# A change to a kernel

A Trainium2 kernel in Tile for eight cores. Each change is traced through the code before it is run; then its result is given, and at the end why.

## The inputs

From the reference program:

~~~python
kernel_name = 'mk_cond_seq_d2_seqx_r2_e56039'
~~~

The reference program's inputs, by name, type and shape, before any split over the cores:

~~~text
x: bfloat16 [8, 1024, 512]
cond_1024: bfloat16 [8, 512]
L0_cond_Wqkv: bfloat16 [512, 1536]
L0_cond_bqkv: bfloat16 [1536]
L0_cond_Wproj: bfloat16 [512, 512]
L0_cond_bproj: bfloat16 [512]
L0_cond_W1: bfloat16 [512, 2048]
L0_cond_b1: bfloat16 [2048]
L0_cond_W2: bfloat16 [2048, 512]
L0_cond_b2: bfloat16 [512]
L0_cond_Wt: bfloat16 [512, 3072]
L0_cond_bt: bfloat16 [3072]
L0_cond_g1: bfloat16 [512]
L0_cond_be1: bfloat16 [512]
L0_cond_g2: bfloat16 [512]
L0_cond_be2: bfloat16 [512]
L1_cond_w_proj: bfloat16 [1024, 512]
L1_cond_b_proj: bfloat16 [1024]
L1_cond_rms_weight: bfloat16 [512]
~~~

## The kernel

This version passes the check below.

~~~python
from collections import deque
import concourse.bass as bass
from concourse import mybir
from concourse.masks import make_identity
BF = mybir.dt.bfloat16
F32 = mybir.dt.float32
ALU = mybir.AluOpType
ACT = mybir.ActivationFunctionType
AX = mybir.AxisListType
CHUNKS = [(0, 256), (256, 256), (512, 256), (768, 128), (896, 128)]
MAGIC = 12582912.0
EPS_Q = 1e-5
def input_shard_spec():
    return {
        "x": (("core_a", "core_b", "hbm"), None, None),
        "cond_1024": (("core_a", "core_b", "hbm"), None),
    }
def kernel(tc, ins, outs):
    nc = tc.nc
    out = outs[0]
    g = lambda n: ins["L0_cond_" + n]
    l1 = lambda n: ins["L1_cond_" + n]
    x_d = ins["x"][0]
    c_d = ins["cond_1024"]
    PE, SC, DV = mybir.EngineType.PE, mybir.EngineType.Activation, mybir.EngineType.DVE
    from contextlib import ExitStack
    es = ExitStack()
    with es:
        P = es.enter_context(tc.sbuf_pool(name="const", bufs=1))
        w2b = es.enter_context(tc.sbuf_pool(name="work2", bufs=2))
        w1b = es.enter_context(tc.sbuf_pool(name="work1", bufs=1))
        sm = es.enter_context(tc.sbuf_pool(name="small", bufs=4))
        U = es.enter_context(tc.sbuf_pool(name="union", bufs=1))
        KB = 1024
        O_WT, O_WQKV, O_HT, O_XB, O_XN, O_WPJ, O_WL = 0, 24 * KB, 36 * KB, 44 * KB, 52 * KB, 56 * KB, 60 * KB
        O_WQ = 68 * KB
        O_PT = 70 * KB
        def pt_tile():
            return U.tile([128, 2, 512], BF, name="pt", tag="pt", bufs=10, offset=O_PT)
        ps_s = es.enter_context(tc.psum_pool(name="ps_s", bufs=3))
        ps_o = es.enter_context(tc.psum_pool(name="ps_o", bufs=1))
        ps_d = es.enter_context(tc.psum_pool(name="ps_d", bufs=1))
        def stile():
            return ps_s.tile([128, 2, 512], F32, name="s", tag="s")
        rowc = P.tile([4, 128], BF, name="rowc")
        rows = P.tile([44, 128], BF, name="rows")
        rows2 = P.tile([36, 128], BF, name="rows2")
        R = {}
        def ld_rows(eng, tile_, base, name, ap, off, n):
            eng.dma_start(
                out=tile_[off : off + n, :], in_=ap.rearrange("(a p) -> a p", p=128)
            )
            R[name] = base + off
        xb = U.tile([128, 8, 512], BF, name="xb", offset=O_XB)
        x_t = x_d.rearrange("(t p) f -> p t f", p=128)
        wt = U.tile([128, 4, 3072], BF, name="wt", offset=O_WT)
        wt_t = g("Wt").rearrange("(k p) n -> p k n", p=128)
        wqkv = U.tile([128, 4, 1536], BF, name="wqkv", offset=O_WQKV)
        wqkv_t = g("Wqkv").rearrange("(k p) n -> p k n", p=128)
        nc.sync.dma_start(out=xb[:, 0:2, :], in_=x_t[:, 0:2, :])
        ld_rows(nc.scalar, rowc, 0, "c", c_d[0], 0, 4)
        ld_rows(nc.sync, rows, 4, "bt", g("bt"), 0, 24)
        nc.sync.dma_start(out=xb[:, 2:4, :], in_=x_t[:, 2:4, :])
        ld_rows(nc.sync, rows, 4, "g1", g("g1"), 24, 4)
        ld_rows(nc.sync, rows, 4, "be1", g("be1"), 28, 4)
        nc.sync.dma_start(out=wt[:, :, 0:1024], in_=wt_t[:, :, 0:1024])
        ld_rows(nc.sync, rows, 4, "bqkv", g("bqkv"), 32, 12)
        nc.sync.dma_start(out=wqkv[:, :, 0:1024], in_=wqkv_t[:, :, 0:1024])
        nc.sync.dma_start(out=xb[:, 4:6, :], in_=x_t[:, 4:6, :])
        nc.sync.dma_start(out=xb[:, 6:8, :], in_=x_t[:, 6:8, :])
        nc.sync.dma_start(out=wqkv[:, :, 1024:1536], in_=wqkv_t[:, :, 1024:1536])
        ld_rows(nc.sync, rows2, 48, "g2", g("g2"), 0, 4)
        ld_rows(nc.sync, rows2, 48, "be2", g("be2"), 4, 4)
        ld_rows(nc.sync, rows2, 48, "b1", g("b1"), 8, 16)
        ld_rows(nc.sync, rows2, 48, "bp1", l1("b_proj"), 24, 8)
        ld_rows(nc.sync, rows2, 48, "rmsw", l1("rms_weight"), 32, 4)
        nc.sync.dma_start(out=wt[:, :, 1024:2048], in_=wt_t[:, :, 1024:2048])
        nc.sync.dma_start(out=wt[:, :, 2048:3072], in_=wt_t[:, :, 2048:3072])
        wpj = U.tile([128, 4, 512], BF, name="wpj", offset=O_WPJ)
        nc.sync.dma_start(out=wpj[:], in_=g("Wproj").rearrange("(k p) n -> p k n", p=128))
        bcs = P.tile([128, 5, 512], BF, name="bcs")
        for i, ap in enumerate(
            [g("bt")[1024:1536], g("bt")[2560:3072], g("bproj"), g("b2"), c_d[0]]
        ):
            nc.sync.dma_start(out=bcs[:, i, :], in_=ap[0:512].partition_broadcast(128))
        wl = U.tile([128, 8, 512], BF, name="wl", offset=O_WL)
        nc.sync.dma_start(out=wl[:], in_=l1("w_proj").rearrange("(a p) n -> p a n", p=128))
        w1 = P.tile([128, 4, 2048], BF, name="w1")
        nc.sync.dma_start(out=w1[:], in_=g("W1").rearrange("(k p) n -> p k n", p=128))
        w2 = P.tile([128, 16, 512], BF, name="w2")
        nc.sync.dma_start(out=w2[:], in_=g("W2").rearrange("(k p) n -> p k n", p=128))
        idb = P.tile([128, 128], BF, name="idb")
        make_identity(nc, idb[:])
        idf = P.tile([128, 128], F32, name="idf")
        mhalf = P.tile([128, 8], F32, name="mhalf")
        nc.vector.memset(mhalf[:], -0.5)
        onesf = P.tile([128, 128], F32, name="onesf")
        nc.vector.memset(onesf[:], 1.0)
        vaug = P.tile([128, 8, 16, 33], BF, name="vaug")
        nc.vector.memset(vaug[:, :, :, 32:33], 1.0)
        with tc.manual_schedule(engines={PE, SC, DV}):
            cols = P.tile([128, 48], F32, name="cols")
            cols2 = P.tile([128, 36], F32, name="cols2")
            warm = U.tile([128, 512], BF, name="warm", offset=O_WQ)
            nc.vector.memset(warm[:], 0.0)
            wps_ = stile()
            def warmup(n):
                for _ in range(n):
                    nc.tensor.matmul(wps_[:, 0, :], warm[:, 0:128], warm[:], start=True, stop=True)
            mv0 = sm.tile([128, 4, 2], F32, name="mv0")
            def bn0(t):
                st = sm.tile([128, 6], F32, name="st", tag="st")
                nc.vector.bn_stats(st[:], xb[:, t, :])
                nc.vector.bn_aggr(mv0[:, t, :], st[:])
            warmup(6)
            bn0(0)
            tps = stile()
            rps = tps[:, 0, :].bitcast(BF)
            nc.tensor.transpose(rps[:, 0:4], rowc[:, :], idb[0:4, 0:4])
            nc.vector.tensor_copy(cols[:, 0:4], rps[:, 0:4])
            warmup(4)
            bn0(1)
            def col(n, i=0, m=1):
                r = R[n] + i
                return cols[:, r : r + m] if r < 48 else cols2[:, r - 48 : r - 48 + m]
            th = sm.tile([128, 4], F32, name="th")
            nc.scalar.activation(th[:], col("c", 0, 4), ACT.Tanh, scale=0.5)
            sc1 = sm.tile([128, 4], F32, name="sc1")
            nc.vector.tensor_scalar(sc1[:], th[:], 0.5, 0.5, op0=ALU.mult, op1=ALU.add)
            sc = P.tile([128, 4], BF, name="sc")
            nc.vector.tensor_tensor(sc[:], sc1[:], col("c", 0, 4), op=ALU.mult)
            scb = U.tile([128, 4, 128], BF, name="scb", offset=O_WQ + KB)
            bn0(2)
            bn0(3)
            nc.tensor.transpose(rps[:, 4:48], rows[:, :], idb[0:44, 0:44])
            warmup(6)
            def tp_cols(ps, js):
                for n, j in enumerate(js):
                    for k in range(4):
                        nc.tensor.matmul(
                            ps[:, n : n + 1],
                            wt[:, k, j * 128 : (j + 1) * 128],
                            sc[:, k : k + 1],
                            start=(k == 0),
                            stop=(k == 3),
                        )
            def mod_pre(j0, nm):
                if nm in bt1s:
                    return bt1s[nm]
                bt1 = P.tile([128, 4], F32, name="bt1" + nm)
                nc.vector.tensor_scalar(bt1[:], col("bt", j0 + 4, 4), 1.0, None, op0=ALU.add)
                bt1s[nm] = bt1
                return bt1
            bt1s = {}
            def mod_coef(ps, j0, gn, bn, nm):
                bt1 = mod_pre(j0, nm)
                s1 = sm.tile([128, 4], F32, name="s1" + nm)
                nc.vector.tensor_tensor(s1[:], ps[:, 4:8], bt1[:], op=ALU.add)
                sh = sm.tile([128, 4], F32, name="sh" + nm)
                nc.vector.tensor_tensor(sh[:], ps[:, 0:4], col("bt", j0, 4), op=ALU.add)
                a = P.tile([128, 4], F32, name="a" + nm)
                nc.vector.tensor_tensor(a[:], s1[:], col(gn, 0, 4), op=ALU.mult)
                b = P.tile([128, 4], F32, name="b" + nm)
                nc.vector.tensor_tensor(b[:], s1[:], col(bn, 0, 4), op=ALU.mult)
                nc.vector.tensor_tensor(b[:], b[:], sh[:], op=ALU.add)
                return a, b
            tp1 = stile()[:, 0, :]
            tp_cols(tp1, range(0, 8))
            tail_mode = [False]
            def ln_stats(srcs, nm):
                n = len(srcs)
                mv = sm.tile([128, 4, 2], F32, name="mv" + nm, tag="mv")
                for i, s in enumerate(srcs):
                    st = sm.tile([128, 6], F32, name="st", tag="st")
                    nc.vector.bn_stats(st[:], s)
                    nc.vector.bn_aggr(mv[:, i, :], st[:])
                ve = sm.tile([128, 4], F32, name="ve" + nm, tag="ve")
                nc.vector.tensor_scalar(ve[:, 0:n], mv[:, 0:n, 1], 1e-5, None, op0=ALU.add)
                rs = sm.tile([128, 4], F32, name="rs" + nm, tag="rs")
                nc.gpsimd.tensor_tensor(rs[:, 0:n], ve[:, 0:n], mhalf[:, 0:n], op=ALU.pow)
                return mv, rs
            hT = U.tile([128, 4, 1024], BF, name="hT", offset=O_HT)
            qT = [P.tile([128, 1024], BF, name=f"qT{j}") for j in range(4)]
            kT = [P.tile([128, 1024], BF, name=f"kT{j}") for j in range(4)]
            xns = {}
            def ln1_norm(G, pr):
                if pr == 0:
                    xns[G] = U.tile([128, 4, 512], BF, name=f"xn{G}", offset=O_XN)
                xn = xns[G]
                ts = [4 * G + 2 * pr, 4 * G + 2 * pr + 1]
                if G == 0:
                    mv, rs = mv0, rs0
                else:
                    mv, rs = ln_stats([xb[:, t, :] for t in ts], f"g{G}{pr}")
                o = 2 * pr if G == 0 else 0
                for i, t in enumerate(ts):
                    nc.vector.tensor_scalar(
                        xn[:, 2 * pr + i, :], xb[:, t, :], mv[:, o + i, 0:1], rs[:, o + i : o + i + 1],
                        op0=ALU.subtract, op1=ALU.mult,
                    )
            def ln1_tr2(G):
                xn = xns[G]
                pb = stile()[:].rearrange("p a b -> p (a b)").bitcast(BF)
                for k in range(4):
                    for i in range(4):
                        nc.tensor.transpose(
                            pb[:, k * 512 + i * 128 : k * 512 + (i + 1) * 128],
                            xn[:, i, k * 128 : (k + 1) * 128], idb[:],
                        )
                for k in range(4):
                    nc.vector.tensor_scalar(
                        hT[:, k, G * 512 : (G + 1) * 512], pb[:, k * 512 : (k + 1) * 512],
                        a1[:, k : k + 1], b1m[:, k : k + 1], op0=ALU.mult, op1=ALU.add,
                    )
            def ln1_tr(G):
                xn = xns[G]
                for kp in range(2):
                    s = stile()
                    for kk in range(2):
                        pb = s[:, kk, :].bitcast(BF)
                        for i in range(4):
                            nc.tensor.transpose(
                                pb[:, i * 128 : (i + 1) * 128],
                                xn[:, i, (kp * 2 + kk) * 128 : (kp * 2 + kk + 1) * 128], idb[:],
                            )
                    for kk in range(2):
                        k = kp * 2 + kk
                        pb = s[:, kk, :].bitcast(BF)
                        dst = hT[:, k, G * 512 : (G + 1) * 512]
                        if kk == 0:
                            nc.vector.tensor_scalar(
                                dst, pb[:, 0:512], a1[:, k : k + 1], b1m[:, k : k + 1],
                                op0=ALU.mult, op1=ALU.add,
                            )
                        else:
                            nc.scalar.activation(
                                dst, pb[:, 0:512], ACT.Identity,
                                bias=b1m[:, k : k + 1], scale=a1[:, k : k + 1],
                            )
            def dps():
                return ps_d.tile([128, 512], F32, name="d", tag="d")
            def qk_mm(ps, ft, G):
                for k in range(4):
                    nc.tensor.matmul(
                        ps, wqkv[:, k, ft * 128 : (ft + 1) * 128],
                        hT[:, k, G * 512 : (G + 1) * 512], start=(k == 0), stop=(k == 3),
                    )
            def qk_ev(dst, ps, ft, G, act=False):
                if act:
                    nc.scalar.activation(
                        dst[:, G * 512 : (G + 1) * 512], ps, ACT.Identity, bias=col("bqkv", ft)
                    )
                else:
                    nc.vector.tensor_scalar(
                        dst[:, G * 512 : (G + 1) * 512], ps, col("bqkv", ft), None, op0=ALU.add
                    )
            def qk_proj(dst, ft, G):
                ps = dps()[:]
                qk_mm(ps, ft, G)
                qk_ev(dst, ps, ft, G)
            def qk_pair(j, G, act=False):
                s = stile()
                qk_mm(s[:, 0, :], 4 + j, G)
                qk_mm(s[:, 1, :], j, G)
                qk_ev(kT[j], s[:, 0, :], 4 + j, G)
                qk_ev(qT[j], s[:, 1, :], j, G, act)
            def v_mm(ps, t):
                for k in range(4):
                    nc.tensor.matmul(
                        ps, hT[:, k, t * 128 : (t + 1) * 128], wqkv[:, k, 1024:1536],
                        start=(k == 0), stop=(k == 3),
                    )
            def v_ev(ps, t):
                nc.vector.tensor_copy(
                    vaug[:, t, :, 0:32], ps.rearrange("p (h d) -> p h d", d=32)
                )
            def v_proj(t):
                ps = dps()[:]
                v_mm(ps, t)
                v_ev(ps, t)
            def v_pair(t):
                s = stile()
                for i in range(2):
                    v_mm(s[:, i, :], t + i)
                for i in range(2):
                    v_ev(s[:, i, :], t + i)
            ve0 = sm.tile([128, 4], F32, name="ve0")
            nc.vector.tensor_scalar(ve0[:], mv0[:, :, 1], 1e-5, None, op0=ALU.add)
            rs0 = sm.tile([128, 4], F32, name="rs0")
            nc.gpsimd.tensor_tensor(rs0[:], ve0[:], mhalf[:, 0:4], op=ALU.pow)
            nc.vector.tensor_copy(cols[:, 4:48], rps[:, 4:48])
            mod_pre(0, "m1")
            nc.vector.tensor_copy(idf[:], idb[:])
            ln1_norm(0, 0)
            ln1_norm(0, 1)
            a1, b1m = mod_coef(tp1, 0, "g1", "be1", "m1")
            ln1_tr(0)
            qk_pair(0, 0, act=True)
            nc.vector.tensor_copy(scb[:], sc[:].unsqueeze(2).to_broadcast([128, 4, 128]))
            ln1_norm(1, 0)
            ln1_norm(1, 1)
        with tc.manual_schedule(engines={PE, SC}):
            xr = P.tile([128, 8, 512], F32, name="xr")
            rw = P.tile([128, 2, 512], F32, name="rw")
            wrow, srow = (rw[:, i, :] for i in range(2))
            gb = P.tile([128, 2, 512], BF, name="gb")
            gate1, gate2 = (gb[:, i, :] for i in range(2))
            r1 = P.tile([128, 2, 512], BF, name="r1")
            wps = P.tile([128, 4, 512], BF, name="wps")
            b1c = P.tile([128, 16], F32, name="b1c")
            w2s = w2
            a2b = {}
            def f_rows2():
                ps = dps()
                pb = ps[:].bitcast(BF)
                nc.tensor.transpose(pb[:, 0:36], rows2[0:36, :], idb[0:36, 0:36])
                nc.vector.tensor_copy(cols2[:], pb[:, 0:36])
            def f_mod2():
                ps = dps()
                tp_cols(ps, range(12, 20))
                a2, b2 = mod_coef(ps, 12, "g2", "be2", "m2")
                b2b = P.tile([128, 4], BF, name="b2b")
                nc.vector.tensor_copy(b2b[:], b2[:])
                a2b["a2"], a2b["b2b"] = a2, b2b
            def f_w1bias():
                ps = dps()
                for f in range(16):
                    for k in range(4):
                        nc.tensor.matmul(
                            ps[:, f : f + 1], w1[:, k, f * 128 : (f + 1) * 128],
                            a2b["b2b"][:, k : k + 1], start=(k == 0), stop=(k == 3),
                        )
                nc.vector.tensor_tensor(b1c[:], ps[:, 0:16], col("b1", 0, 16), op=ALU.add)
                for k in range(4):
                    nc.vector.tensor_scalar(
                        w1[:, k, :], w1[:, k, :], a2b["a2"][:, k : k + 1], None, op0=ALU.mult
                    )
            def f_gate(dst, c0, bi):
                def f():
                    ps = dps()
                    for k in range(4):
                        nc.tensor.matmul(
                            ps[:], scb[:, k, :], wt[:, k, c0 : c0 + 512],
                            start=(k == 0), stop=(k == 3),
                        )
                    nc.vector.tensor_tensor(dst, ps[:], bcs[:, bi, :], op=ALU.add)
                return f
            bvb = P.tile([128, 4, 128], BF, name="bvb")
            def f_bv():
                nc.vector.tensor_copy(
                    bvb[:], col("bqkv", 8, 4).unsqueeze(2).to_broadcast([128, 4, 128])
                )
                ps = dps()
                for k in range(4):
                    nc.tensor.matmul(
                        ps[:], bvb[:, k, :], wpj[:, k, :], start=(k == 0), stop=(k == 3)
                    )
                rt = w2b.tile([128, 512], BF, name="rt", tag="wq2")
                nc.vector.tensor_tensor(rt[:], ps[:], bcs[:, 2, :], op=ALU.add)
                nc.vector.tensor_tensor(r1[:, 0, :], rt[:], gate1, op=ALU.mult)
                for t in range(8):
                    f_xr(t)
                for k in range(4):
                    nc.vector.tensor_tensor(wps[:, k, :], wpj[:, k, :], gate1, op=ALU.mult)
                nc.gpsimd.tensor_tensor(r1[:, 1, :], bcs[:, 3, :], gate2, op=ALU.mult)
            def f_xr(t):
                nc.gpsimd.tensor_tensor(xr[:, t, :], xb[:, t, :], r1[:, 0, :], op=ALU.add)
            def f_w2s(k0):
                nc.vector.tensor_tensor(
                    w2s[:, k0 : k0 + 2, :], w2[:, k0 : k0 + 2, :],
                    gate2.unsqueeze(1).to_broadcast([128, 2, 512]), op=ALU.mult,
                )
            def f_w2p(k):
                nc.gpsimd.tensor_tensor(w2s[:, k, :], w2[:, k, :], gate2, op=ALU.mult)
            def f_l1_a():
                cb = bcs[:, 4, :]
                am = sm.tile([128, 1], F32, name="am")
                nc.vector.tensor_reduce(
                    am[:], cb, axis=AX.X, op=ALU.max, apply_absolute_value=True
                )
                nc.vector.tensor_scalar(am[:], am[:], EPS_Q, None, op0=ALU.max)
                ivs = P.tile([128, 1], F32, name="ivs")
                nc.vector.tensor_scalar(ivs[:], am[:], 1.0 / 127.0, None, op0=ALU.mult)
                scl = P.tile([128, 1], F32, name="scl")
                nc.vector.reciprocal(scl[:], am[:])
                nc.vector.tensor_scalar(scl[:], scl[:], 127.0, None, op0=ALU.mult)
                cf = w1b.tile([128, 512], F32, name="cf", tag="cbt")
                nc.vector.tensor_scalar(cf[:], cb, scl[:], MAGIC, op0=ALU.mult, op1=ALU.add)
                nc.vector.tensor_scalar(
                    cf[:], cf[:], MAGIC + 127.0, MAGIC - 128.0, op0=ALU.min, op1=ALU.max
                )
                cq = U.tile([128, 512], BF, name="cq", offset=O_WQ)
                nc.vector.tensor_scalar(cq[:], cf[:], -MAGIC, None, op0=ALU.add)
                rsum = P.tile([128, 8], F32, name="rsum")
                a2b["cq"], a2b["rsum"], a2b["ivs"] = cq, rsum, ivs
            def f_l1_s(a):
                nc.vector.tensor_reduce(
                    a2b["rsum"][:, a : a + 1], wl[:, a, :], axis=AX.X, op=ALU.add,
                    apply_absolute_value=True,
                )
            def f_l1_b():
                rs1 = sm.tile([128, 1], F32, name="rs1")
                nc.vector.tensor_reduce(rs1[:], a2b["rsum"][:], axis=AX.X, op=ALU.add)
                ps = dps()
                nc.tensor.matmul(ps[:, 0:1], onesf[:], rs1[:], start=True, stop=True)
                mean = P.tile([128, 1], F32, name="mean")
                nc.vector.tensor_scalar(
                    mean[:], ps[:, 0:1], 1.0 / (1024 * 512), EPS_Q, op0=ALU.mult, op1=ALU.max
                )
                hi = P.tile([128, 2], F32, name="hi")
                nc.vector.tensor_scalar(hi[:, 0:1], mean[:], 0.5, None, op0=ALU.mult)
                nc.vector.tensor_scalar(hi[:, 1:2], mean[:], -0.5, None, op0=ALU.mult)
                emb = P.tile([128, 2, 8], F32, name="emb2")
                a2b["emb2"], a2b["mean"], a2b["hi"] = emb, mean, hi
            def f_l1_q(a, i):
                t3 = w2b.tile([128, 512], BF, name="wq3", tag="wq3")
                nc.vector.scalar_tensor_tensor(
                    t3[:], wl[:, a, :], a2b["hi"][:, i : i + 1], a2b["cq"][:],
                    op0=ALU.is_lt if i else ALU.is_gt, op1=ALU.mult,
                    accum_out=a2b["emb2"][:, i, a : a + 1],
                )
            def f_l1_c():
                emb = P.tile([128, 8], F32, name="emb")
                a2b["emb"] = emb
                e2 = a2b["emb2"]
                nc.vector.tensor_tensor(emb[:], e2[:, 0, :], e2[:, 1, :], op=ALU.subtract)
                nc.vector.tensor_scalar(
                    emb[:], emb[:], a2b["mean"][:], a2b["ivs"][:], op0=ALU.mult, op1=ALU.mult
                )
                nc.vector.tensor_tensor(emb[:], emb[:], col("bp1", 0, 8), op=ALU.add)
                wc = P.tile([128, 4], F32, name="wc")
                nc.vector.tensor_scalar(wc[:], emb[:, 0:4], 1.0, None, op0=ALU.add)
                nc.vector.tensor_tensor(wc[:], wc[:], col("rmsw", 0, 4), op=ALU.mult)
                a2b["wc"] = wc
            def f_l1_d(which):
                src = a2b["wc"][:, 0:4] if which == 0 else a2b["emb"][:, 4:8]
                cbt = w1b.tile([128, 4, 128], F32, name="cbt", tag="cbt")
                nc.vector.tensor_copy(cbt[:], src.unsqueeze(2).to_broadcast([128, 4, 128]))
                ps = dps()
                for k in range(4):
                    nc.tensor.matmul(
                        ps[:, k * 128 : (k + 1) * 128], cbt[:, k, :], idf[:],
                        start=True, stop=True,
                    )
                nc.vector.tensor_copy(wrow if which == 0 else srow, ps[:])
            chains = []
            def qt_pair(j):
                s = stile()
                for i in range(2):
                    qk_mm(s[:, i, :], j + i, 1)
                for i in range(2):
                    qk_ev(qT[j + i], s[:, i, :], j + i, 1)
            pre = {
                0: lambda: v_pair(0),
                1: lambda: qk_pair(1, 0),
                2: lambda: ln1_tr2(1),
                3: lambda: v_pair(4),
                4: lambda: v_pair(6),
                5: lambda: qk_pair(2, 0),
                6: lambda: qk_pair(3, 0),
            }
            def l1_fin():
                f_l1_c()
                f_l1_d(0)
            at = {
                0: lambda: v_proj(2),
                1: lambda: v_proj(3),
                2: lambda: qk_proj(kT[0], 4, 1),
                3: lambda: qk_proj(kT[1], 5, 1),
                4: f_rows2,
                5: lambda: qk_proj(kT[2], 6, 1),
                6: lambda: qk_proj(kT[3], 7, 1),
                7: f_mod2,
                8: f_gate(gate1, 1024, 0),
                9: f_gate(gate2, 2560, 1),
                10: f_bv,
                11: f_w1bias,
                12: lambda: qk_proj(qT[0], 0, 1),
                13: lambda: qk_proj(qT[1], 1, 1),
                14: f_l1_b,
                15: lambda: qk_proj(qT[2], 2, 1),
                16: lambda: qk_proj(qT[3], 3, 1),
            }
            side = deque()
            side.append((4, f_l1_a))
            for a in range(8):
                side.append((5, lambda a=a: f_l1_s(a)))
            for k0 in range(0, 8, 2):
                side.append((12, lambda k0=k0: f_w2s(k0)))
            for a in range(8):
                for i in range(2):
                    side.append((15, lambda a=a, i=i: f_l1_q(a, i)))
            side.append((15, f_l1_c))
            poolq = deque(range(8, 16))
            cond2 = deque([lambda: f_l1_d(0), lambda: f_l1_d(1)])
            def run_need(p):
                if p in pre:
                    pre.pop(p)()
            def take_side(p):
                if side and p >= side[0][0]:
                    side.popleft()[1]()
            def slot(p):
                if p >= 11 and poolq:
                    f_w2p(poolq.popleft())
                if p in at:
                    at.pop(p)()
                    take_side(p)
                    return
                if p > 15 and not side and cond2:
                    cond2.popleft()()
                    return
                for ch in sorted(eligible(), key=lambda c: c["q"][0][0] not in ("ot", "proj", "h2")):
                    q = ch["q"]
                    if p >= mlp_from and q[0][0] != "burst" and p >= q[0][1] + ch["p"]:
                        q.popleft()[2]()
                        ch["p"] = p
                        take_side(p)
                        return
                for _ in range(3):
                    take_side(p)
            def eligible():
                r = []
                for i, ch in enumerate(chains):
                    if ch["q"] and (ch["small"] or not any(c["q"] for c in chains[:i])):
                        r.append(ch)
                return r
            def burst_chain(p):
                for ch in eligible():
                    if ch["q"][0][0] == "burst" and p >= ch["p"] + ch["q"][0][1] and p > w2_ready:
                        return ch
                return None
            def l1_done():
                while side:
                    side.popleft()[1]()
                while cond2:
                    cond2.popleft()()
            mlp_from, w2_ready = 18, 19
            ev_tiles = {}
            tail_cc = []
            def ev_tile(tk):
                return U.tile(
                    [128, 8, 512], BF, name=f"every_{tk}",
                    offset=O_PT + (tk - 6) * 8 * KB if tk >= 6 else O_WT + (tk % 2) * 8 * KB,
                )
            def send(cc, recv, dst, src):
                inc = cc.remote_dma_broadcast_einops(
                    dst[:], src[:], remote_sem=recv, repeat="R p f -> S p R f"
                )
                cc.wait_inc(recv, inc, acquire=[dst[:]])
            def bcast(dst, src):
                if tail_cc:
                    send(tail_cc[0], tail_cc.pop(1), dst, src)
                    return
                with tc.collective(
                    replica_groups=[list(range(8))], shared_outs=[dst[:]], sems=1
                ) as cc:
                    send(cc, cc.sems[0], dst, src)
            def mlp_chunk(ci, p0, last):
                q0, Q = CHUNKS[ci]
                nq = Q // 128
                on = on_tiles[ci]
                t0 = q0 // 128
                st = {"u": 0}
                small = Q == 128
                nsm = ci - (len(CHUNKS) - 2)
                x1 = U.tile(
                    [128, nq, 512], F32, name=f"x1_{ci}",
                    offset=O_HT + ((4 + 2 * nsm) * KB if small else 0),
                )
                o_x1b = (6, 4)[nsm] if small else (ci % 2) * 6
                x1b = U.tile([128, nq, 512], F32, name=f"x1b_{ci}", offset=O_XB + o_x1b * KB)
                onT = U.tile(
                    [128, 4, Q], BF, name=f"onT_{ci}", offset=O_WPJ + ((2 + nsm) * KB if small else 0)
                )
                if small:
                    o_s = (O_XN + 2 * KB, O_WT + 20 * KB)[nsm]
                    xn2 = U.tile([128, nq, 512], BF, name=f"xn2_{ci}", offset=o_s)
                    h2T = U.tile([128, 4, Q], BF, name=f"h2T_{ci}", offset=o_s + KB)
                    o_h = (O_WQKV + 8 * KB, O_WT + 16 * KB)[nsm]
                else:
                    xn2 = w1b.tile([128, 2, 512], BF, name="xn2", tag="xn2")
                    h2T = w1b.tile([128, 4, 256], BF, name="h2T", tag="h2T")
                    o_h = O_WQKV
                h1 = U.tile([128, 16, Q], BF, name=f"h1_{ci}", offset=o_h)
                gT = h1
                def f_ot():
                    ps = dps()
                    pb = ps[:].bitcast(BF)
                    for k in range(4):
                        for qs in range(nq):
                            nc.tensor.transpose(
                                pb[:, k * Q + qs * 128 : k * Q + (qs + 1) * 128],
                                on[:, qs, k * 128 : (k + 1) * 128], idb[:],
                            )
                    nc.vector.tensor_copy(
                        onT[:, :, 0:Q], pb[:, 0 : 4 * Q].rearrange("p (k q) -> p k q", k=4)
                    )
                def f_proj(qs):
                    ps = dps()
                    for k in range(4):
                        nc.tensor.matmul(
                            ps[:], onT[:, k, qs * 128 : (qs + 1) * 128], wps[:, k, :],
                            start=(k == 0), stop=(k == 3),
                        )
                    nc.vector.tensor_tensor(x1[:, qs, :], ps[:], xr[:, t0 + qs, :], op=ALU.add)
                    mv, rs = ln_stats([x1[:, qs, :]], f"c{ci}{qs}")
                    nc.vector.tensor_scalar(
                        xn2[:, qs, :], x1[:, qs, :], mv[:, 0, 0:1], rs[:, 0:1],
                        op0=ALU.subtract, op1=ALU.mult,
                    )
                def f_h2():
                    for i in range(nq):
                        (nc.vector if tail_mode[0] else nc.gpsimd).tensor_tensor(x1b[:, i, :], x1[:, i, :], r1[:, 1, :], op=ALU.add)
                    ps = dps()
                    pb = ps[:].bitcast(BF)
                    for k in range(4):
                        for i in range(nq):
                            nc.tensor.transpose(
                                pb[:, k * Q + i * 128 : k * Q + (i + 1) * 128],
                                xn2[:, i, k * 128 : (k + 1) * 128], idb[:],
                            )
                    nc.vector.tensor_copy(
                        h2T[:, :, 0:Q], pb[:, 0 : 4 * Q].rearrange("p (k q) -> p k q", k=4)
                    )
                fpu = 512 // Q
                def w1_mm(ps, u):
                    for i in range(fpu):
                        f = u * fpu + i
                        for k in range(4):
                            nc.tensor.matmul(
                                ps[:, i * Q : (i + 1) * Q], w1[:, k, f * 128 : (f + 1) * 128],
                                h2T[:, k, 0:Q], start=(k == 0), stop=(k == 3),
                            )
                def w1_ev(ps, u):
                    nc.vector.tensor_tensor(
                        h1[:, u * fpu : (u + 1) * fpu, 0:Q],
                        ps.rearrange("p (f q) -> p f q", q=Q),
                        b1c[:, u * fpu : (u + 1) * fpu].unsqueeze(2).to_broadcast([128, fpu, Q]),
                        op=ALU.add,
                    )
                def f_w1(u):
                    st["u"] = u + 1
                    ps = dps()[:]
                    w1_mm(ps, u)
                    w1_ev(ps, u)
                def w1_pair(u):
                    s = stile()
                    for i in range(2):
                        w1_mm(s[:, i, :], u + i)
                    for i in range(2):
                        w1_ev(s[:, i, :], u + i)
                nu = 16 // fpu
                half = nu - 2 if nu == 8 else nu // 2
                hf = half * fpu
                def f_gelu(hh):
                    fs = slice(hf, 16) if hh else slice(0, hf)
                    nc.scalar.activation(gT[:, fs, 0:Q], h1[:, fs, 0:Q], ACT.Gelu)
                def f_burst(qk_next):
                    f_gelu(0)
                    for u in range(half, nu, 2):
                        w1_pair(u)
                    f_gelu(1)
                    r = qk_next()
                    f_w2h(0, 0)
                    f_w2h(0, 1)
                    return r
                def f_w2h(qs, part):
                    if part == 0:
                        st["d"] = dps()[:]
                    for k in range(part * 8, part * 8 + 8):
                        nc.tensor.matmul(
                            st["d"], gT[:, k, qs * 128 : (qs + 1) * 128], w2s[:, k, :],
                            start=(k == 0), stop=(k == 15),
                        )
                    if part == 1:
                        st["n"] = qs + 1
                        f_fin([qs], st["d"])
                def t_gelu(u, n):
                    nc.scalar.activation(
                        gT[:, u * fpu : (u + n) * fpu, 0:Q], h1[:, u * fpu : (u + n) * fpu, 0:Q], ACT.Gelu
                    )
                def t_w1(u):
                    w1_pair(u)
                    t_gelu(u, 1)
                    t_gelu(u + 1, 1)
                def t_w1s(u):
                    f_w1(u)
                    t_gelu(u, 1)
                def t_w2(part):
                    if part == 0:
                        st["s"] = stile()
                    f_w2(part)
                def tail_items(q):
                    r = []
                    for it in q:
                        if it[0] == "ot":
                            r.append((it[2], 0.5, 0.9))
                        elif it[0] == "proj":
                            r.append((it[2], 1.1, 2.9))
                        elif it[0] == "h2":
                            r.append((it[2], 0.5, 0.9))
                        elif it[0] == "burst":
                            u = st["u"]
                            if u:
                                r.append((lambda u=u: t_gelu(0, u), 0.0, 0.0))
                            if u % 2:
                                r.append((lambda u=u: t_w1s(u), 1.1, 0.0))
                                u += 1
                            for v in range(u, nu, 2):
                                r.append((lambda v=v: t_w1(v), 2.2, 2.6 if v + 2 >= nu else 0.0))
                            for part in range(4):
                                r.append((lambda part=part: t_w2(part), 1.1 * nq, 0.0))
                            break
                        elif it[0] == "w2":
                            r.append((it[2], 2.1, 0.0))
                    return r
                def f_w2(part):
                    for qs in range(nq):
                        f_w2q(qs, part)
                    if part == 3:
                        f_fin(range(nq))
                def f_w2q(qs, part):
                    ps = st["s"][:, qs, :]
                    for k in range(part * 4, part * 4 + 4):
                        nc.tensor.matmul(
                            ps, gT[:, k, qs * 128 : (qs + 1) * 128], w2s[:, k, :],
                            start=(k == 0), stop=(k == 15),
                        )
                def f_fin(qr, dsrc=None):
                    if not last:
                        l1_done()
                    ms = sm.tile([128, 2], F32, name="ms", tag="ms")
                    x2s, ys = [], []
                    for n, qs in enumerate(qr):
                        tk = t0 + qs
                        x2 = U.tile([128, 512], F32, name=f"x2_{tk}", offset=O_WL + (tk % 2) * 2 * KB)
                        x2s.append(x2)
                        nc.vector.tensor_tensor(x2[:], st["s"][:, qs, :] if dsrc is None else dsrc, x1b[:, qs, :], op=ALU.add)
                    for n, qs in enumerate(qr):
                        jk = w2b.tile([128, 512], BF, name="jk", tag="jk")
                        nc.vector.scalar_tensor_tensor(
                            jk[:], x2s[n][:], 1.0 / 512.0, x2s[n][:], op0=ALU.mult, op1=ALU.mult,
                            accum_out=ms[:, n : n + 1],
                        )
                    nc.vector.tensor_scalar(ms[:, 0:len(qr)], ms[:, 0:len(qr)], 1e-6, None, op0=ALU.add)
                    inv = sm.tile([128, 2], F32, name="inv", tag="inv")
                    nc.gpsimd.tensor_tensor(inv[:, 0:len(qr)], ms[:, 0:len(qr)], mhalf[:, 0:len(qr)], op=ALU.pow)
                    for n, qs in enumerate(qr):
                        tk = t0 + qs
                        y = U.tile([128, 512], F32, name=f"y_{tk}", offset=O_WL + 4 * KB + (tk % 2) * 2 * KB)
                        ys.append(y)
                        nc.vector.scalar_tensor_tensor(
                            y[:], x2s[n][:], inv[:, n : n + 1], wrow, op0=ALU.mult, op1=ALU.mult
                        )
                    for n, qs in enumerate(qr):
                        tk = t0 + qs
                        yo = U.tile([128, 512], BF, name=f"yo_{tk}", offset=O_WQ + (tk % 2) * KB)
                        (nc.vector if tail_mode[0] else nc.gpsimd).tensor_tensor(
                            yo[:], ys[n][:], srow, op=ALU.add
                        )
                        every = ev_tiles.pop(tk) if tk in ev_tiles else ev_tile(tk)
                        bcast(every, yo)
                        nc.sync.dma_start(
                            out=out[:, tk * 128 : tk * 128 + 128, :].rearrange("r p f -> p r f"), in_=every[:]
                        )
                q = deque()
                q.append(("ot", p0 + 1, f_ot))
                for qs in range(nq):
                    q.append(("proj", 1, lambda qs=qs: f_proj(qs)))
                q.append(("h2", 3 if ci == 0 else 2, f_h2))
                for u in range(half):
                    q.append(("w1", 1, lambda u=u: f_w1(u)))
                q.append(("burst", 1, f_burst))
                for qs in range(1, nq):
                    for part in range(2):
                        q.append(("w2", 1, lambda qs=qs, part=part: f_w2h(qs, part)))
                chains.append({"q": q, "st": st, "t0": t0, "nq": nq, "ci": ci, "small": small, "p": 0, "tail": tail_items})
            periods = []
            for ci, (q0, Q) in enumerate(CHUNKS):
                kpb = max(1, 512 // Q)
                for j in range(4):
                    for kb in range(8 // kpb):
                        periods.append((ci, j, kb, kpb))
            av_order = list(periods)
            periods[2:8] = [periods[i] for i in (4, 5, 2, 3, 6, 7)]
            on_tiles = {}
            o_ps = {}
            SCALE = 32.0**-0.5
            def emit_qk(p):
                ci, j, kb, kpb = periods[p]
                q0, Q = CHUNKS[ci]
                res = [stile(), stile()]
                for i in range(kpb):
                    kt = kb * kpb + i
                    for h in range(4):
                        nc.tensor.matmul(
                            res[h // 2][:, h % 2, i * Q : (i + 1) * Q],
                            kT[j][32 * h : 32 * h + 32, kt * 128 : (kt + 1) * 128],
                            qT[j][32 * h : 32 * h + 32, q0 : q0 + Q],
                            start=True, stop=True,
                        )
                return res
            def emit_exp(p, ss):
                ci, j, kb, kpb = periods[p]
                q0, Q = CHUNKS[ci]
                W = Q * kpb
                res = []
                for s in ss:
                    pt = pt_tile()
                    nc.scalar.activation(pt[:, :, 0:W], s[:, :, 0:W], ACT.Exp, scale=SCALE)
                    res.append(pt)
                return res
            def emit_av(p, key, pts):
                ci, j, kb, kpb = key
                q0, Q = CHUNKS[ci]
                nq = Q // 128
                if kb == 0:
                    o_ps["t"] = ps_o.tile([128, 2, 4, 33], F32, name="o", tag="o")
                o = o_ps["t"]
                for i in range(kpb):
                    kt = kb * kpb + i
                    for qs in range(nq):
                        for h in range(4):
                            nc.tensor.matmul(
                                o[:, qs, h, :],
                                pts[h // 2][:, h % 2, i * Q + qs * 128 : i * Q + (qs + 1) * 128],
                                vaug[:, kt, 4 * j + h, :],
                                start=(kt == 0 and qs == 0 and h == 0), stop=(kt == 7),
                                skip_group_check=True,
                            )
                if kb == 8 // kpb - 1:
                    if j == 0:
                        on_tiles[ci] = P.tile([128, CHUNKS[ci][1] // 128, 512], BF, name=f"on_{ci}")
                    on = on_tiles[ci]
                    rec = sm.tile([128, 2, 4], F32, name="rec", tag="rec")
                    nc.vector.reciprocal(rec[:, 0:nq, :], o[:, 0:nq, :, 32])
                    nc.vector.tensor_tensor(
                        on[:, 0:nq, j * 128 : (j + 1) * 128].rearrange("p q (h d) -> p q h d", d=32),
                        o[:, 0:nq, :, 0:32],
                        rec[:, 0:nq, :].unsqueeze(3).to_broadcast([128, nq, 4, 32]),
                        op=ALU.mult,
                    )
                    if j == 3:
                        mlp_chunk(ci, p + 1, ci == len(CHUNKS) - 1)
            NP = len(periods)
            ss = emit_qk(0)
            done = {}
            nav = 0
            def avs(p, upto, limit):
                nonlocal nav
                n = 0
                while nav < NP and n < limit and av_order[nav] in done and done[av_order[nav]][0] <= upto:
                    emit_av(p, av_order[nav], done.pop(av_order[nav])[1])
                    nav += 1
                    n += 1
            for p in range(NP):
                bc = burst_chain(p)
                if bc is not None:
                    pts = emit_exp(p, ss)
                    done[periods[p]] = (p, pts)
                    avs(p, p - 1, 2)
                    bc["p"] = p
                    ss = bc["q"].popleft()[2](lambda: emit_qk(p + 1) if p + 1 < NP else None)
                    continue
                run_need(p)
                nss = emit_qk(p + 1) if p + 1 < NP else None
                pts = emit_exp(p, ss)
                done[periods[p]] = (p, pts)
                avs(p, p - 1, 2)
                slot(p)
                ss = nss
            avs(NP, NP, NP)
            now = 0.0
            l1_done()
            tail_mode[0] = True
            tails = [[0.0, deque(ch["tail"](ch["q"]))] for ch in chains if ch["q"]]
            left = [ch for ch in chains if ch["q"]]
            tks = [ch["t0"] + n for ch in left for n in range(ch["st"].get("n", 0), ch["nq"])]
            for tk in tks:
                ev_tiles[tk] = ev_tile(tk)
            outs_t = [ev_tiles[tk] for tk in tks]
        with (
            tc.manual_schedule(engines={PE, SC, mybir.EngineType.Pool}),
            tc.collective(
                replica_groups=[list(range(8))], shared_outs=[e[:] for e in outs_t], sems=len(outs_t)
            ) as cc,
        ):
            if True:
                tail_cc.append(cc)
                tail_cc.extend(cc.sems)
                while any(t[1] for t in tails):
                    live = [t for t in tails if t[1]]
                    rdy = [t for t in live if t[0] <= now]
                    lead = [t for t in rdy if t[1][0][2] > 0.5]
                    t = lead[0] if lead else rdy[0] if rdy else min(live, key=lambda t: t[0])
                    now = max(now, t[0])
                    fn, cost, lat = t[1].popleft()
                    fn()
                    now += cost
                    t[0] = now + lat
~~~

## The check

Each version is built for the chip and then run in the instruction-level simulator with its race detector on. The run must end, and the outputs must be finite and agree with the reference within bounds. A version can fail by a data race, a semaphore race, a deadlock, NaN or inf, wrong values, a read of memory that it has not written, or a refusal by the build. The simulator fills memory that was never written with NaN and refuses most reads of bytes that still belong to an earlier tile. Tile gives a tile its slot at its first write; tiles of one tag take their slots in the order in which the code first writes them, while other ready work may be reordered; a deadlock over slots is found when the kernel is built. The race detector takes semaphore waits and drains, with what follows from them, as order. Queue order serves between TensorE's matmuls and transposes, except in the row-tile case below; on another engine it does not order a compute instruction's write after an earlier compute instruction's read, whatever the distance. It also counts as data races, when nothing orders them, two engines on one PSUM bank and 32-partition quadrant, reads included; two matmuls from different row tiles of one tiling mode into one bank and quadrant; and two Pool instructions in which different Q7 cores both read or both write the same 16 partitions, the cores being counted from each operand's start partition. A wait on an engine's compute instruction covers its earlier compute instructions. Most reads of SBUF or PSUM bytes last written under another tensor's name are refused, padding included.

## Change 1, to the kernel above

~~~diff
--- before.py
+++ after.py
@@ -7,7 +7,7 @@
 ALU = mybir.AluOpType
 ACT = mybir.ActivationFunctionType
 AX = mybir.AxisListType
-CHUNKS = [(0, 256), (256, 256), (512, 256), (768, 128), (896, 128)]
+CHUNKS = [(0, 256), (256, 256), (512, 128), (640, 128), (768, 128), (896, 128)]
 MAGIC = 12582912.0
 EPS_Q = 1e-5
 def input_shard_spec():
@@ -502,6 +502,12 @@
             def slot(p):
                 if p >= 11 and poolq:
                     f_w2p(poolq.popleft())
+                hold = [c for c in chains if c["st"].get("held")]
+                if hold:
+                    hold[0]["q"].popleft()[2]()
+                    hold[0]["p"] = p
+                    take_side(p)
+                    return
                 if p in at:
                     at.pop(p)()
                     take_side(p)
@@ -521,10 +527,15 @@
             def eligible():
                 r = []
                 for i, ch in enumerate(chains):
-                    if ch["q"] and (ch["small"] or not any(c["q"] for c in chains[:i])):
+                    if ch["q"] and not any(
+                        c["q"] for c in chains[: i - 1 if ch["small"] else i]
+                        if c["small"] == ch["small"]
+                    ):
                         r.append(ch)
                 return r
             def burst_chain(p):
+                if any(c["st"].get("held") for c in chains):
+                    return None
                 for ch in eligible():
                     if ch["q"][0][0] == "burst" and p >= ch["p"] + ch["q"][0][1] and p > w2_ready:
                         return ch
@@ -562,18 +573,18 @@
                 t0 = q0 // 128
                 st = {"u": 0}
                 small = Q == 128
-                nsm = ci - (len(CHUNKS) - 2)
+                nsm = ci % 2
                 x1 = U.tile(
                     [128, nq, 512], F32, name=f"x1_{ci}",
                     offset=O_HT + ((4 + 2 * nsm) * KB if small else 0),
                 )
-                o_x1b = (6, 4)[nsm] if small else (ci % 2) * 6
+                o_x1b = (4, 10)[nsm] if small else (ci % 2) * 6
                 x1b = U.tile([128, nq, 512], F32, name=f"x1b_{ci}", offset=O_XB + o_x1b * KB)
                 onT = U.tile(
                     [128, 4, Q], BF, name=f"onT_{ci}", offset=O_WPJ + ((2 + nsm) * KB if small else 0)
                 )
                 if small:
-                    o_s = (O_XN + 2 * KB, O_WT + 20 * KB)[nsm]
+                    o_s = (O_WT + 22 * KB, O_WT + 20 * KB)[nsm]
                     xn2 = U.tile([128, nq, 512], BF, name=f"xn2_{ci}", offset=o_s)
                     h2T = U.tile([128, 4, Q], BF, name=f"h2T_{ci}", offset=o_s + KB)
                     o_h = (O_WQKV + 8 * KB, O_WT + 16 * KB)[nsm]
@@ -665,6 +676,7 @@
                     f_w2h(0, 1)
                     return r
                 def f_w2h(qs, part):
+                    st["held"] = part == 0
                     if part == 0:
                         st["d"] = dps()[:]
                     for k in range(part * 8, part * 8 + 8):
~~~

### Trace

1. The hunks, in order.
 - `CHUNKS` becomes two chunks of 256 and four of 128.
 - `slot` gains a `hold` branch ahead of `at`, `cond2` and the chains.
 - `eligible` changes which chains may run: a chain waits only on chains of its own size, and a small one skips its immediate predecessor.
 - `burst_chain` returns None while a chain is held.
 - `nsm = ci % 2`; small `x1b` moves to `O_XB` + 4/10 KB; small `xn2`/`h2T` with nsm 0 move to `O_WT` + 22/23 KB.
 - `f_w2h` sets `st["held"]`, which concerns the one slot of tag "d" in `ps_d`.

2. Periods. A 256 chunk has kpb 2, so 4·4 = 16 periods; a 128 chunk has kpb 4, so 4·2 = 8. The total is 16+16+8·4 = 64, as before. Chunk c0 owns p 0-15, c1 16-31, c2 32-39, c3 40-47, c4 48-55, c5 56-63. The permutation of `periods[2:8]` stays inside c0. The `on_` tiles take 2·2 KB + 4·1 KB = 8 KB, against 3·2 + 2·1 = 8 KB earlier, so pool "const" does not grow.

3. Layout of the union in KB. wt 0-24, wqkv 24-36, hT 36-44, xb 44-52, xn 52-56, wpj 56-60, wl 60-68, O_WQ 68-70, pt 70-90.
 - `x1`: big 36-40; small 40-42 (c2, c4) and 42-44 (c3, c5).
 - `x1b`: c0 44-48, c1 50-54; small 48-50 and 54-56.
 - `onT`: big 56-58; small 58-59 and 59-60.
 - `xn2`/`h2T` small: 22-23/23-24 and 20-21/21-22.
 - `h1`: big 24-32; small 32-36 and 16-20.
 - `ev_tile` for tk below 6: 0-8 and 8-16; tk 6: 70-78; tk 7: 78-86.
 No two concurrent tiles overlap. The old small `xn2` at 54-56 would have met the new `x1b`, but it moved to 22-24. Old owners: xn1 ends with `ln1_tr2(1)` at p 2, wt with the gates at p 9, xb with `f_xr` at p 10, hT and wqkv with `qk_proj(qT[3], 3, 1)` at p 16. The first MLP write comes at p 18.

4. Question: do c2/c4 or c3/c5, which share every small buffer, ever interleave? For i = 4 the slice is `chains[:3]`, whose small member is c2. For i = 5 it is `chains[:4]`, with c2 and c3. So c4 needs c2 empty and c5 needs c2 and c3 empty. A small chunk has nq 1, so its burst is its last item and runs through `f_fin`. That closes the loop part. The tail, however, builds `tails` from all chains with no call of `eligible`, so whatever is left at p 63 decides.

5. Hand run of `slot`. `side` has 1+8+4+16+1 = 30 items. One goes in each slot p 4-16 (13), leaving 17. At p 17 three go (14). c0 was created at p 16 with p0 = 17, so ot is at 18, proj at 19 and 20; side 11. At 21 and 22 three each (5). h2 at 23 (3+20), w1 at 24-27, side reaches 0 at 27. `cond2` takes 28 and 29, so wrow and srow are traced before any `f_fin`. w1 at 30, 31; burst at 32. w2 part 0 at 33 sets held; at 34 the hold branch takes part 1.

6. c1 was created at 32 (p0 33), waits for c0, and has ot at 35, proj 36 and 37, h2 39, w1 at 40, 41. c2 is created at 40 (ot from 42): ot 42, proj 43. c1 w1 at 44, since c2's h2 needs 45. c2 h2 at 45. c1 w1 at 46, 47, 48; c1 burst at 49. c3 is created at 48: ot 50, proj 51. At 52, c3's h2 needs 53, so c1 w2 part 0 runs and sets held. At 53 c3's h2 would be due and sorts first, and it calls `dps()` while `st["d"]` has not been read. That would ask for the only "d" slot in the middle of a group. The hold branch runs part 1 first, so the cycle does not form.

7. Continuing: c3 h2 at 54; c2 w1 at 55, 56; c2 burst at 57, ending with tk 4. c4 was created at 56 (p0 57): ot 58, proj 59. c3 w1 at 60, c4 h2 at 61, c3 w1 at 62. At 63 c3's burst satisfies 63 >= 62+1, and `burst_chain` returns it. `qk_next` gives None there because p+1 = NP. c3 ends with tk 5 in the loop. `avs(NP, NP, NP)` then creates c5.

8. So the tail holds only c4 and c5, with tk 6 and 7. They have opposite parity, hence different buffers, and c2 and c3 are finished. That answers step 4. c4 has `st["u"]` = 0 and its w1 items unrun; `tail_items` skips them and its burst case emits `t_w1(0)` and `t_w1(2)`, then four `t_w2`. No chain ends the loop held, since only c0 and c1 have w2 items and they finish at 34 and 53.

9. Tail slots. Each of c4 and c5 may hold one "s" slot over its `t_w2` parts, leaving a third for `t_w1`. `f_ot`, `f_proj` and `f_h2` each use and drain "d" within one call. `sems=len(outs_t)` is now 2, and `tail_cc.pop(1)` is called twice, once per `f_fin`. `ev_tile(6)` and `ev_tile(7)` cover pt bytes, but they are first written after all AV matmuls are traced, so no later pt tile wants them.

10. In-loop broadcasts now cover tk 0-5. Question: does tk 4 at 0-8 land on bytes that the output DMA of tk 2 still reads? Each goes through its own `tc.collective` with `shared_outs=[dst[:]]`, the path that tk 2 over tk 0 also takes. Tile orders the local DMA read and the new tile on the overlapping bytes; how the collective tells peers is not printed. All cores trace the same order 0..7, so their waits pair. The tk 5 collective sits just before the tail block, which puts Pool under manual order; the printed lines show no reversed dependence there.

11. Bursts on the small chunks: half = 2, nu = 4, one `w1_pair(2)`, two gelus, then both halves of `f_w2h`. "s" demand is one slot plus the two of `qk_next`, within three, as current scores have been read by `emit_exp`. Gelu covers `h1[:, 0:8]` then `8:16`, all written by `w1_ev`, so no unwritten bytes are read. `f_w2h` has start at k 0 and stop at 15, one group in one bank; the Trainium skill's PSUM page asks for that first flag, and no second group opens in the bank.

12. PSUM row tiles in `emit_qk` for Q = 128: the four heads go to `res[h // 2][:, h % 2]`, four separate 2 KB banks, so no two row tiles share one. `x1b` in the loop is added on Pool from SBUF only, which the skill's PSUM rule allows. New offsets are multiples of 1 KB, so alignment is met.

13. Weighing. The riskiest new access is c4 and c5 reusing the buffers of c2 and c3; `eligible` closes it in the loop, and c3's burst at exactly p 63 closes it for the tail. The "d" slot between w2 halves is closed by the hold branch. What remains open is the unseen collective machinery near the tail. The forecast is a pass.

Verdict before the run: it passes the check (chance of passing: 83 in 100).

### Result

The version passed the check.

## Why change 1 passed

A near version deadlocked:

~~~text
concourse.bass_interp.DeadlockException: Deadlock detected!
Tile d_3081 (needed by I-3082, InstMatmult from kernel.py::621) is waiting for a slot of tag 'd' (without tag= or offset=, a tile's tag is its name) of pool 'ps_d' (bufs=1); all of that tag's slots are held by d_3032.
If the tiles on a line above must be live at the same time, raise bufs= for their tag or give some of them another tag.
Core 0, ins I-3083, InstMatmult from kernel.py::621 deadlocked waiting for instruction I-3082, InstMatmult from kernel.py::621 to start in instruction I-3083
[cut]
~~~

From that version to this one:

~~~diff
--- before.py
+++ after.py
@@ -503,4 +503,10 @@
                 if p >= 11 and poolq:
                     f_w2p(poolq.popleft())
+                hold = [c for c in chains if c["st"].get("held")]
+                if hold:
+                    hold[0]["q"].popleft()[2]()
+                    hold[0]["p"] = p
+                    take_side(p)
+                    return
                 if p in at:
                     at.pop(p)()
@@ -529,4 +535,6 @@
                 return r
             def burst_chain(p):
+                if any(c["st"].get("held") for c in chains):
+                    return None
                 for ch in eligible():
                     if ch["q"][0][0] == "burst" and p >= ch["p"] + ch["q"][0][1] and p > w2_ready:
@@ -669,4 +677,5 @@
                     return r
                 def f_w2h(qs, part):
+                    st["held"] = part == 0
                     if part == 0:
                         st["d"] = dps()[:]
~~~

The weak place is `st["d"] = dps()[:]` in `f_w2h`. Part 0 takes the only slot of tag "d" (`ps_d`, `bufs=1`), and `f_fin` reads it only after part 1, which for the queued "w2" items comes at least one period later. Any other `dps()` traced between them waits for a slot whose release needs matmuls traced behind it on the tensor queue, which `manual_schedule` keeps in traced order.

By hand, c1's part 0 falls at p 52, and at p 53 c3's "h2" is due (51 + 2) and sorts ahead of "w2". The near version would then call `f_h2`, whose `dps()` closes the cycle. Its message says this: a "d" tile is "waiting for a slot of tag 'd'" held by `d_3032`, with bufs=1. Its line 621, counted back from the hunk headers of the near version, is the `nc.tensor.transpose(` of `f_h2`, so the waiter is an `f_h2` tile; that it is c3's, and that the holder is c1's part 0, comes from the hand count, since the message names no chain.

In the passing version `st["held"] = part == 0` marks the open tile and the `hold` branch runs part 1 first. The guard in `burst_chain` covers the same window, though no burst is due at p 34 or p 53.

In the original kernel no other chain was eligible between c0's or c1's halves, and c2 reached no burst in the loop. The deciding rule is from the code and message: one slot, one live tile. Tile refuses at build, so nothing reaches a chip.

The trace in hindsight. The forecast was right. Step 6 decided it: part 0 at p 52, c3's "h2" due at p 53 and sorted first, the hold branch running part 1 instead. The near version's deadlock on tag 'd' fits that step. Recounting the 64 periods, the 30 side items, the bursts at 32, 49, 57 and 63 and the union offsets: step 6 holds. Step 10 rested on collective code and Tile ordering that are not printed, and its order 0 to 7 was stated without running the tail; by hand from the printed costs, tk 6 does finish before tk 7. The pass settles, for the simulator, that collective doubt and the Pool manual-order doubt. Chip behaviour is not run.

To carry over. When a scheduler change lets work chains interleave, list each tile that stays live across two scheduling slots in a `bufs=1` tag, and check which other chain can be picked between its first write and its last read.
